# PSUM hand-over from the layer-1 input turn to the first score items on the tensor engine

A Trainium2 kernel in raw Bass, reviewed for correctness before it was run.

## The reference

~~~python
import numpy as np
import jax
import jax.numpy as jnp
def _softmax(x, axis=-1):
    return jax.nn.softmax(x, axis=axis)
def _gelu(x):
    return jax.nn.gelu(x, approximate=True)
def _silu(x):
    return jax.nn.silu(x)
def _sigmoid(x):
    return jax.nn.sigmoid(x)
def _layernorm(x, axis=-1, eps=1e-05):
    m = jnp.mean(x, axis=axis, keepdims=True)
    v = jnp.var(x, axis=axis, keepdims=True)
    return (x - m) / jnp.sqrt(v + eps)
def _scatter_add(tgt, idx, src, axis=0):
    return tgt.at[idx].add(src)
def _segment_sum(src, seg, n):
    return jax.ops.segment_sum(src, seg, n)
kernel_name = 'mk_xattn_ffn_d2_seqx_r8_2a8dde'
def setup_inputs(seed: int=0):
    np.random.seed(seed)
    _w = jnp.asarray
    def _rec_inputs():
        import jax
        import jax.numpy as jnp
        _rk = jax.random.key(seed)
        x = -0.000125 + 0.9999 * jax.random.normal(jax.random.fold_in(_rk, 1), (2, 512, 128), jnp.float32)
        _lenS = 512 - jax.random.randint(jax.random.fold_in(_rk, 7), (2,), 0, max(1, 512 // 4) + 1, jnp.int32)
        _lenS2 = 154 - jax.random.randint(jax.random.fold_in(_rk, 8), (2,), 0, max(1, 154 // 4) + 1, jnp.int32)
        _ctx_1024P = jax.random.normal(jax.random.fold_in(_rk, 11), (2, 16, 128), jnp.float32)
        _ctx_1024c = jax.random.dirichlet(jax.random.fold_in(_rk, 511), 0.3 * jnp.ones((16,), jnp.float32), (2, 154))
        _ctx_1024t = jnp.einsum('bsk,bkd->bsd', _ctx_1024c, _ctx_1024P)
        _ctx_1024t = _ctx_1024t * jax.lax.rsqrt(jnp.mean(jnp.square(_ctx_1024t)) + 1e-12) * 0.953939
        ctx_1024 = -1.52775e-05 + 0.999936 * (_ctx_1024t + 0.3 * jax.random.normal(jax.random.fold_in(_rk, 611), (2, 154, 128), jnp.float32))
        _validS = jnp.arange(512)[None, :] < _lenS[:, None]
        _validS2 = jnp.arange(154)[None, :] < _lenS2[:, None]
        _causal = jnp.tril(jnp.ones((512, 512), dtype=bool))
        mask_BxS2_bk0 = jnp.logical_not(jnp.broadcast_to(_validS2[:, :], (2, 154)))
        return (x, ctx_1024, mask_BxS2_bk0)
    x, ctx_1024, mask_BxS2_bk0 = _rec_inputs()
    def _L0_xattn_setup():
        import jax, jax.numpy as jnp
        import numpy as np
        DIM = 128
        EPS_DENOM = 1e-06
        EPS_LN = 1e-05
        def _layernorm(x, gamma, beta):
            mu = jnp.mean(x, axis=-1, keepdims=True)
            var = jnp.var(x, axis=-1, keepdims=True)
            return (x - mu) * jax.lax.rsqrt(var + EPS_LN) * gamma + beta
        key = jax.random.key(seed)
        ks = jax.random.split(key, 12)
        B, T, D = (8, 512, DIM)
        s = 1.0 / np.sqrt(D)
        return {'audio': jax.random.normal(ks[0], (B, T, D), jnp.float32), 'video': jax.random.normal(ks[1], (B, T, D), jnp.float32), 'Wq': jax.random.normal(ks[2], (D, D), jnp.float32) * s, 'bq': jax.random.normal(ks[3], (D,), jnp.float32) * 0.02, 'Wk': jax.random.normal(ks[4], (D, D), jnp.float32) * s, 'bk': jax.random.normal(ks[5], (D,), jnp.float32) * 0.02, 'Wv': jax.random.normal(ks[6], (D, D), jnp.float32) * s, 'bv': jax.random.normal(ks[7], (D,), jnp.float32) * 0.02, 'Wo': jax.random.normal(ks[8], (D, D), jnp.float32) * s, 'bo': jax.random.normal(ks[9], (D,), jnp.float32) * 0.02, 'gamma': jnp.ones((D,), jnp.float32), 'beta': jnp.zeros((D,), jnp.float32)}
    _L0_xattn_all = _L0_xattn_setup()
    _L0_xattn_in = {k: v for k, v in _L0_xattn_all.items() if k in ('Wq', 'bq', 'Wk', 'bk', 'Wv', 'bv', 'Wo', 'bo', 'gamma', 'beta')}
    del _L0_xattn_all
    def _L0_ffn_setup():
        import jax, jax.numpy as jnp
        import numpy as np
        from jax import lax
        T, B, I, M, O = (32, 64, 128, 128, 128)
        def _xavier(key, shape):
            fan_out, fan_in = shape
            limit = float(np.sqrt(6.0 / (fan_in + fan_out)))
            return jax.random.uniform(key, shape, jnp.float32, -limit, limit)
        key = jax.random.key(seed)
        ks = jax.random.split(key, 9)
        x = jax.random.normal(ks[0], (T, B, I), jnp.float32)
        return {'x': x, 'wf': _xavier(ks[1], (M, I)), 'uf': _xavier(ks[2], (M, M)), 'bf': jnp.zeros((M,), jnp.float32), 'wi': _xavier(ks[3], (M, I)), 'ui': _xavier(ks[4], (M, M)), 'bi': jnp.zeros((M,), jnp.float32), 'wc': _xavier(ks[5], (M, I)), 'uc': _xavier(ks[6], (M, M)), 'bc': jnp.zeros((M,), jnp.float32), 'wo': _xavier(ks[7], (O, I)), 'uo': _xavier(ks[8], (O, M)), 'bo': jnp.zeros((O,), jnp.float32), 'in_c': jnp.zeros((M,), jnp.float32)}
    _L0_ffn_all = _L0_ffn_setup()
    _L0_ffn_in = {k: v for k, v in _L0_ffn_all.items() if k in ('wf', 'uf', 'bf', 'wi', 'ui', 'bi', 'wc', 'uc', 'bc', 'wo', 'uo', 'bo', 'in_c')}
    del _L0_ffn_all
    def _L1_xattn_setup():
        import jax, jax.numpy as jnp
        import numpy as np
        B, TQ, TK, D, H = (2, 256, 256, 128, 16)
        HD = D // H
        NUM_PAD = 32
        key = jax.random.key(seed)
        ks = jax.random.split(key, 8)
        s = 0.02
        q = jax.random.normal(ks[0], (B, TQ, D), dtype=jnp.float32)
        kv = jax.random.normal(ks[1], (B, TK, D), dtype=jnp.float32)
        key_padding_mask = jnp.broadcast_to(jnp.arange(TK) >= TK - NUM_PAD, (B, TK))
        Wq = jax.random.normal(ks[2], (D, D), dtype=jnp.float32) * s
        bq = jax.random.normal(ks[3], (D,), dtype=jnp.float32) * s
        Wkv = jax.random.normal(ks[4], (D, 2 * D), dtype=jnp.float32) * s
        bkv = jax.random.normal(ks[5], (2 * D,), dtype=jnp.float32) * s
        Wo = jax.random.normal(ks[6], (D, D), dtype=jnp.float32) * s
        bo = jax.random.normal(ks[7], (D,), dtype=jnp.float32) * s
        return {'q': q, 'kv': kv, 'key_padding_mask': key_padding_mask, 'Wq': Wq, 'bq': bq, 'Wkv': Wkv, 'bkv': bkv, 'Wo': Wo, 'bo': bo}
    _L1_xattn_all = _L1_xattn_setup()
    _L1_xattn_in = {k: v for k, v in _L1_xattn_all.items() if k in ('Wq', 'bq', 'Wkv', 'bkv', 'Wo', 'bo')}
    del _L1_xattn_all
    def _L1_ffn_setup():
        import jax, jax.numpy as jnp
        import numpy as np
        D_MODEL = 128
        NUM_EXPERTS = 8
        TOP_K = 2
        B, S = (4, 256)
        key = jax.random.key(seed)
        ks = jax.random.split(key, 7)
        scale_in = 1.0 / np.sqrt(D_MODEL)
        scale_hid = 1.0 / np.sqrt(2 * D_MODEL)
        return {'x': jax.random.normal(ks[0], (B, S, D_MODEL), dtype=jnp.float32), 'Wg': jax.random.normal(ks[1], (D_MODEL, NUM_EXPERTS), dtype=jnp.float32) * scale_in, 'bg': jnp.zeros((NUM_EXPERTS,), dtype=jnp.float32), 'W1': jax.random.normal(ks[2], (NUM_EXPERTS, D_MODEL, 2 * D_MODEL), dtype=jnp.float32) * scale_in, 'b1': jnp.zeros((NUM_EXPERTS, 2 * D_MODEL), dtype=jnp.float32), 'W2': jax.random.normal(ks[3], (NUM_EXPERTS, 2 * D_MODEL, D_MODEL), dtype=jnp.float32) * scale_hid, 'b2': jnp.zeros((NUM_EXPERTS, D_MODEL), dtype=jnp.float32)}
    _L1_ffn_all = _L1_ffn_setup()
    _L1_ffn_in = {k: v for k, v in _L1_ffn_all.items() if k in ('Wg', 'bg', 'W1', 'b1', 'W2', 'b2')}
    del _L1_ffn_all
    return {'x': x, 'ctx_1024': ctx_1024, 'mask_BxS2_bk0': mask_BxS2_bk0, 'L0_xattn_Wq': _L0_xattn_in['Wq'], 'L0_xattn_bq': _L0_xattn_in['bq'], 'L0_xattn_Wk': _L0_xattn_in['Wk'], 'L0_xattn_bk': _L0_xattn_in['bk'], 'L0_xattn_Wv': _L0_xattn_in['Wv'], 'L0_xattn_bv': _L0_xattn_in['bv'], 'L0_xattn_Wo': _L0_xattn_in['Wo'], 'L0_xattn_bo': _L0_xattn_in['bo'], 'L0_xattn_gamma': _L0_xattn_in['gamma'], 'L0_xattn_beta': _L0_xattn_in['beta'], 'L0_ffn_wf': _L0_ffn_in['wf'], 'L0_ffn_uf': _L0_ffn_in['uf'], 'L0_ffn_bf': _L0_ffn_in['bf'], 'L0_ffn_wi': _L0_ffn_in['wi'], 'L0_ffn_ui': _L0_ffn_in['ui'], 'L0_ffn_bi': _L0_ffn_in['bi'], 'L0_ffn_wc': _L0_ffn_in['wc'], 'L0_ffn_uc': _L0_ffn_in['uc'], 'L0_ffn_bc': _L0_ffn_in['bc'], 'L0_ffn_wo': _L0_ffn_in['wo'], 'L0_ffn_uo': _L0_ffn_in['uo'], 'L0_ffn_bo': _L0_ffn_in['bo'], 'L0_ffn_in_c': _L0_ffn_in['in_c'], 'L1_xattn_Wq': _L1_xattn_in['Wq'], 'L1_xattn_bq': _L1_xattn_in['bq'], 'L1_xattn_Wkv': _L1_xattn_in['Wkv'], 'L1_xattn_bkv': _L1_xattn_in['bkv'], 'L1_xattn_Wo': _L1_xattn_in['Wo'], 'L1_xattn_bo': _L1_xattn_in['bo'], 'L1_ffn_Wg': _L1_ffn_in['Wg'], 'L1_ffn_bg': _L1_ffn_in['bg'], 'L1_ffn_W1': _L1_ffn_in['W1'], 'L1_ffn_b1': _L1_ffn_in['b1'], 'L1_ffn_W2': _L1_ffn_in['W2'], 'L1_ffn_b2': _L1_ffn_in['b2']}
def reference(x, ctx_1024, mask_BxS2_bk0, L0_xattn_Wq, L0_xattn_bq, L0_xattn_Wk, L0_xattn_bk, L0_xattn_Wv, L0_xattn_bv, L0_xattn_Wo, L0_xattn_bo, L0_xattn_gamma, L0_xattn_beta, L0_ffn_wf, L0_ffn_uf, L0_ffn_bf, L0_ffn_wi, L0_ffn_ui, L0_ffn_bi, L0_ffn_wc, L0_ffn_uc, L0_ffn_bc, L0_ffn_wo, L0_ffn_uo, L0_ffn_bo, L0_ffn_in_c, L1_xattn_Wq, L1_xattn_bq, L1_xattn_Wkv, L1_xattn_bkv, L1_xattn_Wo, L1_xattn_bo, L1_ffn_Wg, L1_ffn_bg, L1_ffn_W1, L1_ffn_b1, L1_ffn_W2, L1_ffn_b2):
    import jax
    import jax.numpy as jnp
    def _L0_xattn_ref(audio, video, Wq, bq, Wk, bk, Wv, bv, Wo, bo, gamma, beta):
        import jax, jax.numpy as jnp
        import numpy as np
        DIM = 128
        EPS_DENOM = 1e-06
        EPS_LN = 1e-05
        def _layernorm(x, gamma, beta):
            mu = jnp.mean(x, axis=-1, keepdims=True)
            var = jnp.var(x, axis=-1, keepdims=True)
            return (x - mu) * jax.lax.rsqrt(var + EPS_LN) * gamma + beta
        Q = audio @ Wq.T + bq
        K = video @ Wk.T + bk
        V = video @ Wv.T + bv
        Q = jax.nn.elu(Q) + 1.0
        K = jax.nn.elu(K) + 1.0
        KV = jnp.einsum('btd,bte->bde', K, V)
        K_sum = K.sum(axis=1)
        attn_num = jnp.einsum('btd,bde->bte', Q, KV)
        attn_denom = Q * K_sum[:, None, :] + EPS_DENOM
        attn_out = attn_num / attn_denom
        attn_out = attn_out @ Wo.T + bo
        return _layernorm(audio + attn_out, gamma, beta)
    def _L0_ffn_ref(x, wf, uf, bf, wi, ui, bi, wc, uc, bc, wo, uo, bo, in_c):
        import jax, jax.numpy as jnp
        import numpy as np
        from jax import lax
        T, B, I, M, O = (32, 64, 128, 128, 128)
        def _xavier(key, shape):
            fan_out, fan_in = shape
            limit = float(np.sqrt(6.0 / (fan_in + fan_out)))
            return jax.random.uniform(key, shape, jnp.float32, -limit, limit)
        batch = x.shape[1]
        c0 = jnp.broadcast_to(in_c, (batch, in_c.shape[0]))
        def step(c, xt):
            ft = jax.nn.sigmoid(xt @ wf.T + c @ uf.T + bf)
            it = jax.nn.sigmoid(xt @ wi.T + c @ ui.T + bi)
            gt = jnp.tanh(xt @ wc.T + c @ uc.T + bc)
            c = ft * c + it * gt
            return (c, None)
        c_final, _ = lax.scan(step, c0, x)
        h = jnp.tanh(jnp.einsum('tbi,oi->tbo', x, wo) + c_final @ uo.T + bo)
        return h
    def _L1_xattn_ref(q, kv, key_padding_mask, Wq, bq, Wkv, bkv, Wo, bo):
        import jax, jax.numpy as jnp
        import numpy as np
        B, TQ, TK, D, H = (2, 256, 256, 128, 16)
        HD = D // H
        NUM_PAD = 32
        Bc, Tq, Dm = q.shape
        Tk = kv.shape[1]
        scale = HD ** (-0.5)
        Q = (q @ Wq + bq).reshape(Bc, Tq, H, HD).transpose(0, 2, 1, 3)
        KV = (kv @ Wkv + bkv).reshape(Bc, Tk, 2, H, HD).transpose(2, 0, 3, 1, 4)
        K, V = (KV[0], KV[1])
        attn = jnp.einsum('bhqd,bhkd->bhqk', Q, K) * scale
        attn = jnp.where(key_padding_mask[:, None, None, :], -jnp.inf, attn)
        attn = jax.nn.softmax(attn, axis=-1)
        out = jnp.einsum('bhqk,bhkd->bhqd', attn, V)
        out = out.transpose(0, 2, 1, 3).reshape(Bc, Tq, Dm)
        return out @ Wo + bo
    def _L1_ffn_ref(x, Wg, bg, W1, b1, W2, b2):
        import jax, jax.numpy as jnp
        import numpy as np
        D_MODEL = 128
        NUM_EXPERTS = 8
        TOP_K = 2
        B, S = (4, 256)
        Bb, Ss, D = x.shape
        E = Wg.shape[1]
        xf = x.reshape(-1, D)
        logits = xf @ Wg + bg
        probs = jax.nn.softmax(logits, axis=-1)
        w, idx = jax.lax.top_k(probs, TOP_K)
        w = w / jnp.sum(w, axis=-1, keepdims=True)
        comb = jnp.sum(jax.nn.one_hot(idx, E, dtype=xf.dtype) * w[..., None], axis=1)
        h = jax.nn.relu(jnp.einsum('nd,edh->enh', xf, W1) + b1[:, None, :])
        y = jnp.einsum('enh,ehd->end', h, W2) + b2[:, None, :]
        out = jnp.einsum('end,ne->nd', y, comb)
        return out.reshape(Bb, Ss, D)
    x = x + _L0_xattn_ref(_layernorm(x, axis=-1), ctx_1024, L0_xattn_Wq, L0_xattn_bq, L0_xattn_Wk, L0_xattn_bk, L0_xattn_Wv, L0_xattn_bv, L0_xattn_Wo, L0_xattn_bo, L0_xattn_gamma, L0_xattn_beta)
    x = x + _L0_ffn_ref(_layernorm(x, axis=-1), L0_ffn_wf, L0_ffn_uf, L0_ffn_bf, L0_ffn_wi, L0_ffn_ui, L0_ffn_bi, L0_ffn_wc, L0_ffn_uc, L0_ffn_bc, L0_ffn_wo, L0_ffn_uo, L0_ffn_bo, L0_ffn_in_c)
    x = x + _L1_xattn_ref(_layernorm(x, axis=-1), ctx_1024, mask_BxS2_bk0, L1_xattn_Wq, L1_xattn_bq, L1_xattn_Wkv, L1_xattn_bkv, L1_xattn_Wo, L1_xattn_bo)
    x = x + _L1_ffn_ref(_layernorm(x, axis=-1), L1_ffn_Wg, L1_ffn_bg, L1_ffn_W1, L1_ffn_b1, L1_ffn_W2, L1_ffn_b2)
    return x
_drawn_inputs = setup_inputs
def setup_inputs(seed=0):
    import zlib
    import numpy as np
    out = dict(_drawn_inputs(seed))
    spreads = {'L0_xattn_gamma': (1.0, 0.2),
     'L0_xattn_beta': (0.0, 0.1),
     'L0_ffn_bf': (0.0, 0.8),
     'L0_ffn_bi': (0.0, 0.326),
     'L0_ffn_bc': (0.0, 0.1),
     'L0_ffn_bo': (0.0, 0.1),
     'L0_ffn_in_c': (0.0, 0.1),
     'L1_ffn_bg': (0.0, 0.1),
     'L1_ffn_b1': (0.0, 0.1),
     'L1_ffn_b2': (0.0, 0.1)}
    factors = {'L0_xattn_bo': 186.765,
     'L1_xattn_Wq': 59.856,
     'L1_xattn_bq': 200.0,
     'L1_xattn_bkv': 6.443,
     'L0_ffn_uf': 2.907}
    for name, (base, spread) in spreads.items():
        noise = np.random.default_rng([zlib.crc32(name.encode()), seed]).standard_normal(out[name].shape)
        drawn = base * np.exp(spread * noise) if base else spread * noise
        out[name] = jnp.asarray(drawn.astype(out[name].dtype))
    for name, factor in factors.items():
        out[name] = (out[name] * factor).astype(out[name].dtype)
    return out
~~~

## The kernel before

This version failed with a data race:

~~~text
PsumBankConflict: PSUM bank conflict (core 0): Activation READ(bank3) and the earlier PE WRITE(bank3) both use PSUM bank 3, partitions 0-31, and nothing orders them: the earlier instruction is PE instruction #83 and engine Activation is only synchronized with PE instructions through #78. Two engines may not access one 2048-byte PSUM bank within the same 32-partition quadrant at the same time, reads included and whether or not their bytes overlap (here partitions 0-127 on PE and 0-127 on Activation): the bank is one single-ported RAM per partition and the hardware does not arbitrate. On trn2 the NEFF runs to completion and NRT reports TRAINIUM_NC_ERROR_TYPE_PSUM_COLLISION (NRT_EXEC_COMPLETED_WITH_ERR, code 1004), a colliding read can return corrupted data and a colliding Activation or DVE write is mostly dropped; measured for every pairing of a PE write, an Activation read or write and a DVE read or write in one block, clean across quadrants and across banks. Order the two with a semaphore wait, or put them on different banks. (neuron-cc's scheduler fences such pairs, in a pass concourse does not run; Tile serializes the accesses to each PSUM bank.)
Prior Instruction I-942 :  PE Matmult out=[dt.float32@bank3_set+154:[[512, 128], [1, 308]]] in=[dt.float32r@hid_hl_set:[[6144, 97], [160, 2], [1, 154]], dt.float32r@q_s_set+128:[[4096, 97], [1, 128]]] start_tensor_calc=True stop_tensor_calc=True tile_size=(128, 128) tile_position=(0, 0)  update:S[score_mm]++1
[cut]
~~~

Parts that the change does not touch are left out, as marked.

~~~python
from contextlib import ExitStack
import concourse.bass as bass
from concourse import mybir
P = 128
NB = 2
NJ = 4
T = NJ * P
TK = 154
KB = 32
TKP = P + KB
KR = TK - P
H = 16
HD = P // H
HG = 4
HQ = H // HG
GW = 32
E = 8
HC = 2
EPS_LN = 1e-5
EPS_DEN = 1e-6
MASKED = -1.75 * 2.0 ** 127
QK_SCALE = float(HD) ** -0.5
QB = HG * HD
ROW_ONE = 3 * QB
ROW_MAX = ROW_ONE + HG
ROWS_SCORE = ROW_ONE + 1
ROWS_ALL = ROW_MAX + 2 * HG
NMW = ROWS_ALL - ROW_ONE
# ... lines 29 to 33 left out
ALU = mybir.AluOpType
ACT = mybir.ActivationFunctionType
AX = mybir.AxisListType
W_FFN = ("wf", "wi", "wc", "uf", "ui", "uc", "wo", "uo")
C_BQ0, C_BF, C_BI, C_BC, C_INC, C_BOF, C_BK1, C_BQ1, C_B1 = 0, 1, 2, 3, 4, 5, 6, 7, 8
N_COLS = C_B1 + E * HC
R_BO0, R_GAMMA, R_BETA, R_BO1, R_BG = 0, P, 2 * P, 3 * P, 4 * P
R_BK0, R_BV0, R_BV1 = R_BG + E, R_BG + E + P, R_BG + E + 2 * P
N_ROWS = R_BV1 + P
LN_X, LN_R, LN_X1, LN_X2, LN_X3 = range(5)
N_LN = 5
NJ_DVE = 2
T_NORM0, T_NORM1, T_NORM2, T_NORM3, T_TURN, T_PROJ, T_IN, T_GATE, T_PICK, T_COMB = range(10)
UNIT_PE = {1: (0, T_NORM0), 3: (0, T_NORM1), 4: (0, T_NORM2), 5: (0, T_NORM3), 7: (0, T_TURN), 9: (0, T_PROJ),
           11: (1, T_NORM0), 13: (0, T_IN), 15: (0, T_GATE), 18: (1, T_NORM1), 19: (0, T_COMB), 21: (1, T_NORM2)}
UNIT_ACT = {8: (0, T_PROJ), 13: (0, T_IN), 15: (0, T_GATE), 20: (0, T_COMB)}
UNIT_DVE = {1: (0, T_NORM0), 3: (0, T_NORM1), 4: (0, T_NORM2), 5: (0, T_NORM3), 9: (0, T_PROJ), 11: (1, T_NORM0),
            12: (0, T_IN), 15: (0, T_GATE), 16: (0, T_PICK), 18: (1, T_NORM1), 21: (1, T_NORM2)}
TAIL_PE = {1: T_TURN, 2: T_PROJ, 4: T_IN, 5: T_GATE, 7: T_COMB}
TAIL_ACT = {1: T_PROJ, 4: T_IN, 5: T_GATE, 7: T_COMB}
TAIL_DVE = {1: T_PROJ, 2: T_IN, 4: T_GATE, 5: T_PICK}
TAIL_LN = 2
LN_X3_UNIT = 10
LAG = 4
def two_blocks(nc, x, ctxt, mask, w_ctx, w_l0, w_ffn, w_l1, cols, rows, w1, w2, b2, out):
    with ExitStack() as ctx:
        def sb(name, shape, dt=F32):
            return ctx.enter_context(nc.sbuf_tensor(name, shape, dt))
        bank = [ctx.enter_context(nc.psum_tensor(f"bank{i}", [P, 512], F32)) for i in range(8)]
        def sem(name):
            return ctx.enter_context(nc.semaphore(name))
# ... lines 65 to 127 left out
        NPR = 2 * (HG + 1)
# ... lines 129 to 186 left out
        NCB = 3
        comb_b = w1_s[:].rearrange("p e h -> p (e h)")[:, 0:NCB * T].rearrange("p (n t) -> p n t", t=T)
        NH = NB * 3
# ... lines 190 to 267 left out
        s_tr = sem("s_tr")
        s_f_ready = sem("s_f_ready")
        q_mm = sem("q_mm")
        q_hi = sem("q_hi")
# ... lines 272 to 317 left out
        UPB = H + HQ
        UNITS = [(hq, i) for hq in range(HQ) for i in range(HG + 1)]
        UNITS_ALL = NB * UPB
        RING = (0, 1, 6, 7)
        PV = (4, 5)
        TB = (2, 3)
        K_BANK = (0, 2, 3, 7)
        XP = ((4, 5), (2, 3))
        OUT = ((0, slice(0, NJ), XP[0][1]), (1, slice(0, NJ // 2), XP[1][1]), (1, slice(NJ // 2, NJ), XP[0][0]))
        GROUPS = [(b, q, t, min(3, NJ * HG - t)) for b in range(NB) for q in range(HQ) for t in range(0, NJ * HG, 3)]
        GPQ = len(GROUPS) // (NB * HQ)
        Q_BANK = (6, 7, 4, 5)
        ITEMS = []
# ... lines 331 to 337 left out
        ALONE = GPQ + 2
        PER_HQ = (3, 2, 3, 2, 3)
        def items_upto(u):
            return min(len(ITEMS), ALONE + (u + 1) // len(PER_HQ) * sum(PER_HQ) + sum(PER_HQ[:(u + 1) % len(PER_HQ)]))
        def items_after(u):
            return range(items_upto(u - 1) if u >= 0 else 0, items_upto(u))
        for u in range(0, UNITS_ALL, HG + 1):
            assert ITEMS.index(("max", u // (HG + 1))) < items_upto(u - 1)
        def item_bank(item):
            return bank[TB[ITEMS.index(item) % 2]]
        def query_bank(m):
            return bank[Q_BANK[m]] if m < HQ else item_bank(("query", m))
        def pv_done(u):
            return u // (HG + 1) * 2 + (2 if u % (HG + 1) == HG else 1)
        def lo_on_pool(n, c):
            return n != NB * E - 1 and (c == 0 or n % 2 == 0 or n < E)
# ... lines 354 to 379 left out
        def _(pool):
# ... lines 381 to 400 left out
            def weight_lo(k):
                pool.wait_ge(w_hi, k + 1)
                w, h, lo = (w1_s, w1_h, w1_l) if k < 4 else (w2_s, w2_h, w2_l)
                s = slice(2 * (k % 4), 2 * (k % 4) + 2)
                pool.tensor_tensor(lo[:, s], w[:, s], h[:, s].bitcast(F32), ALU.subtract).then_inc(w_lo, 1)
# ... lines 406 to 496 left out
        def _(act):
# ... lines 498 to 504 left out
            def weight_hi(k):
                act.wait_ge(ld_w1 if k < 4 else ld_w2, 16)
                w, h = (w1_s, w1_h) if k < 4 else (w2_s, w2_h)
                s = slice(2 * (k % 4), 2 * (k % 4) + 2)
                nc.scalar.activation(h[:, s], w[:, s], ACT.Copy).then_inc(w_hi, 1)
# ... lines 510 to 565 left out
            for step in range(NB):
                bias = gate0 if step == 0 else gate1
                for g in range(3):
                    if step == 0 and g == 2:
                        copy_out(bank[7][:], z_f[:, 1], z_tr, 2, z_f_ready)
                    act.wait_ge(gates_mm, 3 * step + g + 1)
                    nc.scalar.activation(g_act[:, step, g], bank[3 * step + g][:], ACT.Tanh,
                                         bias=bias[:, g:g + 1], scale=1.0 if g == 2 else 0.5).then_inc(gates_act, 1)
            for b in range(NB):
                act.wait_ge(h_mm, b + 1)
                nc.scalar.activation(h_f[:, b], bank[b][:], ACT.Tanh, bias=col[:, C_BOF:C_BOF + 1],
                                     scale=1.0).then_inc(h_act, 1)
            for b in range(NB):
                normalise(LN_X2, b, lambda b, j: x2[:, b, j], s_n, s_ready_act)
                if b == 0:
                    copy_out(bank[2][:], s_f[:, 0], s_tr, 1, s_f_ready)
            def query_hi(m):
                b, q = divmod(m, HQ)
# ... lines 584 to 608 left out
                    act.wait_ge(gap_ready, b + 1)
                    nc.scalar.activation(gap_e[:, b], gap[:, b], ACT.Exp).then_inc(gap_exp, 1)
                elif piece == T_COMB:
                    copy_out(bank[TB[0]][0:3 * E, 0:T // 2].bitcast(BF16), comb_f[:, b], comb_tr, b + 1,
                             comb_f_ready)
            def spread_comb(n):
                b = n // E
                act.wait_ge(comb_b_mm, n + 1)
                if n >= NCB:
                    act.wait_ge(weighted, (n - NCB + 1) * HC)
                nc.scalar.activation(comb_b[:, n % NCB], bank[XP[b][1]][:], ACT.Copy).then_inc(comb_b_ready, 1)
            def hidden(n):
                b, e = divmod(n, E)
                for c in range(HC):
                    g = n * HC + c
                    act.wait_ge(h1_mm, g + 1)
                    if g >= NH:
                        act.wait_ge(y_mm, (g - NH) // HC + 1)
                        n_pool, n_dve = lo_counts(g - NH + 1)
                        act.wait_ge(hid_lo_pool, n_pool)
                        if n_dve:
                            act.wait_ge(hid_lo_dve, n_dve)
                    v = e * HC + c
                    nc.scalar.activation(hid[:, g % NH], bank[RING[g % 4]][:], ACT.Relu,
                                         bias=col[:, C_B1 + v:C_B1 + v + 1], scale=1.0).then_inc(hid_full, 1)
            def hidden_hi(n):
                g = n * HC + 1
                act.wait_ge(weighted, g + 1)
                nc.scalar.activation(hid_h[:, g % NH], hid[:, g % NH], ACT.Copy).then_inc(hid_hi[1], 1)
            act.wait_ge(kz_ready, 2 * HG)
            query_hi(0)
            copy_out(bank[3][:], s_f[:, 1], s_tr, 2, s_f_ready)
            for m in range(1, HQ):
                query_hi(m)
            for u in range(-1, UNITS_ALL + LAG + 1):
                if 0 <= u < UNITS_ALL:
                    exps(u)
                if u < UNITS_ALL:
                    for i in items_after(u):
                        kind, m = ITEMS[i]
                        if kind == "max":
                            max_out(m)
                        elif kind == "query":
                            query_hi(m)
                if u in (4, 9, 14, 19):
                    weight_hi(4 + u // 5)
                if u == UNITS_ALL + 2:
                    hidden(0)
                m, late = divmod(u - LAG - 1, HG + 1)
                if late == HG and m >= 0:
                    group_out(m)
                if u - UPB in UNIT_ACT:
                    tail(*UNIT_ACT[u - UPB])
            for n in range(NB * E + 1):
                if n < NB * E:
                    spread_comb(n)
                    if n > 0:
                        hidden(n)
                if TAIL_ACT.get(n) == T_COMB:
                    tail(1, T_COMB)
                if n >= 1:
                    hidden_hi(n - 1)
                if n in TAIL_ACT and TAIL_ACT[n] != T_COMB:
                    tail(1, TAIL_ACT[n])
                if n == E + 2:
                    copy_out(bank[XP[0][0]][:], y_f[:, 0], y_mm, E, y_f_ready)
            for k, (_, tiles, _) in enumerate(OUT[1:]):
                c = slice(tiles.start * P, tiles.stop * P)
                copy_out(bank[XP[1][0]][:, c], y_f[:, 1, c], y_mm, NB * E, y_f_ready)
        @block.tensor
        def _(pe):
            def transposes(dst, src, done):
                for j in range(NJ):
                    last = pe.transpose(dst[:, j * P:(j + 1) * P], src[:, j], ident[:])
                last.then_inc(done, 1)
            pe.wait_ge(ld_ctx, 32)
            pe.wait_ge(pad_ready, 1)
            for b in range(NB):
                pe.matmul(bank[b][:, 0:3 * P], ctx_t[:, b, 0:P], wc_s[:, 0:3 * P], start=True, stop=True)\
                  .then_inc(ctx_a_mm, 1)
                if b == 0:
                    pe.wait_ge(ctx_rep_ready, 1)
                pe.matmul(bank[2 + b][:, 0:3 * P], ctx_rep[:, b], wc_s[:, 0:3 * P], start=True, stop=True)\
                  .then_inc(ctx_b_mm, 1)
            pe.wait_ge(consts_ready, 3)
            for b in range(NB):
                pe.wait_ge(a_ready, b + 1)
                pe.wait_ge(a_ready_act, b + 1)
                transposes(bank[6 + b], a_n[:, b], a_tr)
                pe.wait_ge(ld_w0, 16)
                pe.wait_ge(a_f_ready, b + 1)
                pe.matmul(bank[6 + b][:], w0_s[:, 0:P], a_f[:, b], start=True, stop=True).then_inc(q0_mm, 1)
                pe.wait_ge(k0_ready, b + 1)
                pe.wait_ge(v0_ready, b + 1)
                o = bank[4 + b][:, 0:P + 1]
                pe.matmul(o, k0[:, b, 0], v0[:, b, 0], start=True, stop=False)
                pe.matmul(o, k0[0:KR, b, 1], v0[0:KR, b, 1], start=False, stop=True).then_inc(kv0_mm, 1)
            def numerator(b):
                pe.wait_ge(kv0_ready, b + 1)
                pe.wait_ge(q0_ready, b + 1)
                pe.matmul(bank[6 + b][:], kv0[:, b, 0:P], q0[:, b], start=True, stop=True).then_inc(num_mm, 1)
            def project(b):
                pe.wait_ge(u_ready, b + 1)
                for j in range(NJ):
                    last = pe.matmul(bank[4 + b][:, j * P:(j + 1) * P], u_f[:, b, j * P:(j + 1) * P],
                                     w0_s[:, P:2 * P], start=True, stop=True)
                last.then_inc(att0_mm, 1)
            numerator(0)
            numerator(1)
            project(0)
            pe.wait_ge(v1_ready, NB)
            pe.wait_ge(ld_wf, 16)
            pe.wait_ge(ld_col, 16)
            for g in range(3):
                pe.matmul(bank[1][:, g:g + 1], wf_s[:, (3 + g) * P:(4 + g) * P], col[:, C_INC:C_INC + 1],
                          start=True, stop=True)
            pe.wait_ge(blocks_ready, 9)
            for q in range(HQ):
                last = pe.matmul(bank[1][0:ROW_ONE, 8 + 2 * q:10 + 2 * q], ident_r[:, q].rearrange("p k c -> p (k c)"),
                                 col[:, C_BK1:C_BK1 + 2], start=True, stop=True)
            last.then_inc(gate_c_mm, 1)
            project(1)
            for q in range(HQ):
                pe.matmul(bank[K_BANK[q]][0:ROW_ONE, 0:NB * TKP], wk_r[:, q].rearrange("p k c -> p (k c)"),
                          ctx_t[:],
                          start=True, stop=True).then_inc(k_mm, 1)
            pe.wait_ge(gate_c_ready, 1)
            pe.wait_ge(kf_ready, HQ)
            pe.wait_ge(z_ready, 1)
            pe.wait_ge(z_ready_act, 1)
            transposes(bank[6], z_n[:, 0], z_tr)
            for step in range(NB):
                pe.wait_ge(z_f_ready, step + 1)
                for g in range(3):
                    mm = pe.matmul(bank[3 * step + g][:], wf_s[:, g * P:(g + 1) * P], z_f[:, step],
                                   start=True, stop=step == 0)
                    if step == 0:
                        mm.then_inc(gates_mm, 1)
                        if g == 1:
                            pe.wait_ge(z_ready, 2)
                            pe.wait_ge(z_ready_act, 2)
                            transposes(bank[7], z_n[:, 1], z_tr)
            for b in range(NB):
                pe.wait_ge(gates_act, b + 1)
                pe.matmul(bank[b][:], wf_s[:, 6 * P:7 * P], z_f[:, b], start=True, stop=False)
            pe.wait_ge(cell_ready, 1)
            for g in range(3):
                pe.matmul(bank[3 + g][:], wf_s[:, (3 + g) * P:(4 + g) * P], cell[:, 0], start=False, stop=True)\
                  .then_inc(gates_mm, 1)
            pe.wait_ge(uo_ready, 1)
            pe.wait_ge(cell_ready, 2)
            for b in range(NB):
                pe.matmul(bank[b][:], uo_half[:], cell[:, 1], start=False, stop=True).then_inc(h_mm, 1)
            for b in range(NB):
                pe.wait_ge(h_act, b + 1)
                for j in range(NJ):
                    last = pe.transpose(bank[6 + b][:, j * P:(j + 1) * P], h_f[:, b, j * P:(j + 1) * P], ident[:])
                last.then_inc(h_tr, 1)
            pe.wait_ge(gates_act, 6)
            pe.wait_ge(ld_w3, 16)
            def query(m):
                b, q = divmod(m, HQ)
                pe.wait_ge(s_f_ready, b + 1)
                pe.matmul(query_bank(m)[0:ROW_ONE], wq_r[:, q].rearrange("p k c -> p (k c)"), s_f[:, b],
                          start=True, stop=True)\
                  .then_inc(q_mm, 1)
            def turn_in(b):
                pe.wait_ge(s_ready, b + 1)
                pe.wait_ge(s_ready_act, b + 1)
                transposes(bank[2 + b], s_n[:, b], s_tr)
            turn_in(0)
            query(0)
            query(1)
            turn_in(1)
            query(2)
            query(3)
            def scores(n):
                b, q, t0, nt = GROUPS[n]
                o = item_bank(("score", n))
                if n % GPQ == 0:
                    pe.wait_ge(q_lo, b * HQ + q + 1)
                for j in range(t0 // HG, (t0 + nt - 1) // HG + 1):
                    lo, hi = max(t0, j * HG), min(t0 + nt, (j + 1) * HG)
                    last = pe.matmul(o[:, (lo - t0) * TK:(hi - t0) * TK].rearrange("p (g k) -> p g k", k=TK),
                                     q_s[0:ROWS_SCORE, b, q, j * P:(j + 1) * P],
                                     kz[0:ROWS_SCORE, b, q, lo - j * HG:hi - j * HG, 0:TK], start=True, stop=True)
                last.then_inc(score_mm, 1)
            def max_turn(m):
                b, q = divmod(m, HQ)
                pe.wait_ge(nm_parts, m + 1)
                for j in range(NJ):
                    last = pe.matmul(item_bank(("max", m))[ROW_ONE:ROWS_ALL, j * P:(j + 1) * P],
                                     nm_part[:, b, q, j].bitcast(F32), ident[:], start=True, stop=True)
                last.then_inc(nm_tr, 1)
            def wait_item(i):
                kind, m = ITEMS[i]
                pe.wait_ge({"score": max_taken, "max": nm_f_ready, "query": q_lo}[kind], m + 1)
            def item(i):
                if i >= 2:
                    wait_item(i - 2)
                kind, m = ITEMS[i]
                {"score": scores, "max": max_turn, "query": query}[kind](m)
            def st(u):
                b, n = divmod(u, UPB)
                hq, i = UNITS[n]
                pe.wait_ge(nm_f_ready, b * HQ + hq + 1)
                if u >= 4:
                    pe.wait_ge(prob_ready, u - 3)
                elif u >= 2:
                    pe.wait_ge(q_lo, u - 1)
                keys = kz[0:ROWS_ALL, b, hq, i, 0:P] if i < HG else kz_t[0:ROWS_ALL, b, hq].rearrange("p g k -> p (g k)")
                pe.matmul(bank[RING[u % 4]][:], keys, q_s[0:ROWS_ALL, b, hq], start=True, stop=True).then_inc(st_mm, 1)
            def pv(u):
                b, n = divmod(u, UPB)
                hq, i = UNITS[n]
                m = b * HQ + hq
                o = bank[PV[m % 2]]
                if i < HG - 1:
                    return
                pe.wait_ge(prob_ready, u + 1)
                if i == HG - 1:
                    if m == 0:
                        pe.wait_ge(v_ready, 1)
                    pe.wait_ge(*((o_ev_ready, m - 1) if m >= 2 else (q_lo, 3 + m)))
                    for g in range(HG):
                        last = pe.matmul(o[GW * g:GW * g + GW], v_a[:, b, hq * HG + g], prob[:, (u - i + g) % NPR],
                                         start=True, stop=False)
                else:
                    last = pe.matmul(o[:], v_b[:, b, hq], prob[:, u % NPR], start=False, stop=True)
                last.then_inc(pv_mm, 1)
            def tail(b, piece):
                first, second = (bank[i] for i in TB)
                if piece <= T_NORM3:
                    hq = piece - T_NORM0
                    pe.wait_ge(o_ev_ready, b * HQ + hq + 1)
                    if b == 1 and hq < 3:
                        pe.wait_ge((o_f_ready, gap_ready, comb_f_ready)[hq], 1)
                    if b == 0 and hq < 2:
                        for i in (-2, -1):
                            wait_item(i)
                    if hq >= 2:
                        pe.wait_ge(o_normed, b * HQ + hq - 1)
                    for j in range(NJ):
                        last = pe.transpose(bank[TB[hq % 2]][:, j * P:(j + 1) * P],
                                            o_ev[b][hq][:, j * P:(j + 1) * P], ident[:])
                    last.then_inc(o_turned, 1)
                elif piece == T_TURN:
                    pe.wait_ge(o_ready, b + 1)
                    transposes(first, o_t[:, b], o_tr)
                elif piece == T_PROJ:
                    pe.wait_ge(o_f_ready, b + 1)
                    for j in range(NJ):
                        last = pe.matmul(second[:, j * P:(j + 1) * P], o_f[:, b, j * P:(j + 1) * P],
                                         w3_s[:, P:2 * P], start=True, stop=True)
                    last.then_inc(att1_mm, 1)
                elif piece == T_IN:
                    pe.wait_ge(e_ready, b + 1)
                    pe.wait_ge(o_normed, HQ + 1)
                    transposes(first, e_n[:, b], e_tr)
                elif piece == T_GATE:
                    pe.wait_ge(e_f_ready, b + 1)
                    for j in range(NJ):
                        last = pe.matmul(second[:, j * E:(j + 1) * E], e_f[:, b, j * P:(j + 1) * P],
                                         w3_s[:, 2 * P:2 * P + E], start=True, stop=True)
                    last.then_inc(logit_mm, 1)
                elif piece == T_COMB:
                    pe.wait_ge(comb_ready, b + 1)
                    pe.wait_ge(e_l_ready, b + 1)
                    comb_ps = first[0:3 * E, 0:T // 2].bitcast(BF16)
                    for j in range(NJ):
                        last = pe.transpose(comb_ps[:, j * P:(j + 1) * P], comb_part[:, b, j], ident_b[:])
                    last.then_inc(comb_tr, 1)
            def comb_spread(n):
                b, e = divmod(n, E)
                if e == 0:
                    pe.wait_ge(comb_f_ready, b + 1)
                    pe.wait_ge(o_ev_ready, NB * HQ)
                else:
                    pe.wait_ge(comb_b_ready, n)
                pe.matmul(bank[XP[b][1]][:], pick_e[:, e], comb_f[:, b], start=True, stop=True)\
                  .then_inc(comb_b_mm, 1)
            def up(n):
                b, e = divmod(n, E)
                if e == 0:
                    pe.wait_ge(e_l_ready, b + 1)
                for c in range(HC):
                    g = n * HC + c
                    if g == 0:
                        pe.wait_ge(prob_ready, UNITS_ALL)
                        pe.wait_ge(w_lo, 8)
                    if g >= 4:
                        pe.wait_ge(hid_full, g - 3)
                    o = bank[RING[g % 4]][:]
                    wh, wl = w1_h[:, e, c * P:(c + 1) * P], w1_l[:, e, c * P:(c + 1) * P]
                    pe.matmul(o, wh, e_h[:, b], start=True, stop=False)
                    pe.matmul(o, wh, e_l[:, b], start=False, stop=False)
                    pe.matmul(o, wl, e_h[:, b], start=False, stop=True).then_inc(h1_mm, 1)
            def down(n):
                b, e = divmod(n, E)
                y = bank[XP[b][0]][:]
                if e == 0:
                    pe.wait_ge(b2_ready, 1)
                    for k in range(3):
                        pe.matmul(y, b2_part[:, k], comb_f[:, b], start=k == 0, stop=False)
                for c in range(HC):
                    g = n * HC + c
                    pe.wait_ge(hid_hi[c], n + 1)
                    n_pool, n_dve = lo_counts(g + 1)
                    pe.wait_ge(hid_lo_pool, n_pool)
                    if n_dve:
                        pe.wait_ge(hid_lo_dve, n_dve)
                    hh, hl = hid_h[:, g % NH], hid_l[:, g % NH]
                    pe.matmul(y, w2_h[:, e, c], hh, start=False, stop=False)
                    pe.matmul(y, w2_l[:, e, c], hh, start=False, stop=False)
                    last = pe.matmul(y, w2_h[:, e, c], hl, start=False, stop=e == E - 1 and c == HC - 1)
                last.then_inc(y_mm, 1)
            def y_turn(k):
                b, tiles, to = OUT[k]
                pe.wait_ge(y_f_ready, k + 1)
                for j in range(tiles.start, tiles.stop):
                    last = pe.transpose(bank[to][:, j * P:(j + 1) * P], y_f[:, b, j * P:(j + 1) * P], ident[:])
                last.then_inc(y_tr, 1)
            pe.wait_ge(x2_ready, NB)
            pe.wait_ge(q_one, 1)
            for b in range(NB):
                pe.wait_ge(k_masked[b], 32)
            for u in range(-1, UNITS_ALL + LAG):
                if 0 <= u < UNITS_ALL:
                    st(u)
                if u == UNITS_ALL + 2:
                    up(0)
                if u >= LAG:
                    pv(u - LAG)
                if u < UNITS_ALL:
                    for i in items_after(u):
                        item(i)
                if u - UPB in UNIT_PE:
                    tail(*UNIT_PE[u - UPB])
            up(1)
            tail(1, T_NORM3)
            pe.wait_ge(w_lo, 8)
            comb_spread(0)
            for n in range(NB * E + 2):
                if 2 <= n < NB * E:
                    up(n)
                if n in TAIL_PE:
                    tail(1, TAIL_PE[n])
                if n >= 2:
                    down(n - 2)
                if n + 1 < NB * E:
                    comb_spread(n + 1)
                if n == E + 3:
                    y_turn(0)
            y_turn(1)
            y_turn(2)
        @block.vector
        def _(dve):
            steps = [0]
            def link(ins):
                steps[0] += 1
                ins.then_inc(dve_step, 1)
                dve.wait_ge(dve_step, steps[0])
            def ln_stats(n, b, src):
                for j in range(NJ):
                    last = dve.bn_stats(stats[:, n, b, j], src[:, j])
                link(last)
                for j in range(NJ):
                    last = dve.bn_aggr(mv[:, n, b, j], stats[:, n, b, j])
                link(last)
                dve.tensor_scalar(vare[:, n, b], mv[:, n, b, :, 1], EPS_LN, None, ALU.add).then_inc(var_ready, 1)
                dve.tensor_scalar(neg_mean[:, n, b], mv[:, n, b, :, 0], -1.0, None, ALU.mult).then_inc(mean_ready, 1)
            def ln_apply(n, b, src, dst, tiles=NJ):
                dve.wait_ge(rstd_ready, n * NB + b + 1)
                for j in range(tiles):
                    last = dve.scalar_tensor_tensor(out=dst[:, b, j], in0=src[:, b, j], scalar=mv[:, n, b, j, 0:1],
                                                    in1=rstd[:, n, b, j:j + 1].broadcast_to([P, P]),
                                                    op0=ALU.subtract, op1=ALU.mult)
                return last
            def by_tile(ap):
                return ap.rearrange("p (j d) -> p j d", j=NJ)
            dve.memset(ctx_t[:, :, TK:TKP], 0.0).then_inc(pad_ready, 1)
            dve.memset(eps_den[:], EPS_DEN).then_inc(eps_ready, 1)
            dve.memset(v0[:, :, :, P:P + 1], 1.0)
            link(dve.memset(mask_f[:], MASKED))
            link(dve.memset(nm_part[:].bitcast(F32), 0.0))
            dve.memset(nm_part[:, :, :, :, 0:1].bitcast(F32), 1.0)
            link(dve.memset(v_a[:], 0.0))
            dve.wait_ge(ld_x[0], 16)
            ln_stats(LN_X, 0, x_t[:, 0])
            dve.wait_ge(ld_ctx, 32)
            for g in range(HG):
                last = dve.tensor_copy(ctx_rep[:, :, g], ctx_t[:, :, P:TKP])
            last.then_inc(ctx_rep_ready, 1)
            dve.wait_ge(ld_x[1], 16)
            ln_stats(LN_X, 1, x_t[:, 1])
            dve.wait_ge(ld_col, 16)
            dve.tensor_scalar(bq0_1[:], col[:, C_BQ0:C_BQ0 + 1], 1.0, None, ALU.add)
            dve.tensor_scalar(bq0_neg[:], col[:, C_BQ0:C_BQ0 + 1], -1.0, None, ALU.mult).then_inc(bq0_ready, 1)
            link(dve.memset(v_b[:], 0.0))
            dve.memset(v_a[:, :, :, HD:HD + 1], 1.0)
            for g in range(HG):
# ... lines 1010 to 1098 left out
            for step in range(NB):
                dve.wait_ge(gates_act, 3 * step + 1)
                if step == 0:
                    dve.tensor_scalar(g_f[:, 0], g_act[:, 0, 0], 1.0, c0_half[:], ALU.add, ALU.mult)
                else:
                    dve.scalar_tensor_tensor(out=g_f[:, 1], in0=g_act[:, 1, 0], scalar=1.0, in1=cell[:, 0],
                                             op0=ALU.add, op1=ALU.mult)
                dve.wait_ge(gates_act, 3 * step + 3)
                link(dve.scalar_tensor_tensor(out=g_i[:, step], in0=g_act[:, step, 1], scalar=1.0,
                                              in1=g_act[:, step, 2], op0=ALU.add, op1=ALU.mult))
                dve.scalar_tensor_tensor(out=cell[:, step], in0=g_i[:, step], scalar=0.5 if step == 0 else 1.0,
                                         in1=g_f[:, step], op0=ALU.mult, op1=ALU.add).then_inc(cell_ready, 1)
                dve.wait_ge(cell_ready, step + 1)
# ... lines 1112 to 1247 left out
def kernel(**inputs):
# ... lines 1249 to 1275 left out
    for name, v in laid.items():
        v = np.ascontiguousarray(v)
        arrays[f"in_{name}"] = v
        args.append(nc.dram_tensor(f"in_{name}", v.shape, mybir.dt.from_np(v.dtype), kind="ExternalInput").ap())
    args.append(nc.dram_tensor("out_x", (NB, T, P), F32, kind="ExternalOutput").ap())
# ... lines 1281 to 1284 left out
~~~

## The change

Banks 2 and 3 first receive the turned normalised stream of the two batches. They then become the two alternating banks of the score, max and query items. From the third item on, each item already waits for the reader of the item two places earlier. The first two items have no such predecessor, so they now wait until the Scalar engine has copied the turned stream of the matching bank into `s_f`.

~~~diff
--- before.py
+++ after.py
@@ -805,8 +805,10 @@
                 pe.wait_ge({"score": max_taken, "max": nm_f_ready, "query": q_lo}[kind], m + 1)
             def item(i):
                 if i >= 2:
                     wait_item(i - 2)
+                else:
+                    pe.wait_ge(s_f_ready, i + 1)
                 kind, m = ITEMS[i]
                 {"score": scores, "max": max_turn, "query": query}[kind](m)
             def st(u):
                 b, n = divmod(u, UPB)
~~~

## The check

The check is the build for the chip, then a run in the instruction-level simulator with its race detector on. The run must end, and the outputs must be finite and agree with the reference within bounds. The ways it can end:

A. it passes
B. a data race: two accesses to the same memory (SBUF, PSUM or DRAM) that nothing orders, a PSUM bank conflict among them
C. a semaphore race: a wait that different increments can meet, or an increment or clear that is not ordered with a wait and can change what the wait sees
D. deadlock or hang: instructions wait on each other for ever, whether the build finds the cycle, the simulator stops, or the run times out
E. NaN or inf turns up in an output or on the way
F. wrong values: finite, but they differ from the reference by more than the check allows
G. a read of memory that was never written or still holds another tile's data, or an access out of bounds
H. the build refuses the kernel: no space, an operand or instruction that the hardware rules do not allow, or a check of the builder such as low-precision accumulation
I. the chip stops the program with an error

## The review, before the run

**The reported conflict.** Counting tensor-engine matmuls and transposes from the top, the last transpose of `turn_in(1)` is #78. `query(2)` and `query(3)` are #79 and #80, `scores(0)` is #81, and `scores(1)` is #82 and #83. The report's offset 154 and width 308 fit the `j = 1` part of group 1 (`t0 = 3`). A Scalar read synchronised only through #78 is `copy_out(bank[3][:], s_f[:, 1], s_tr, 2, s_f_ready)`. Item 1 therefore overwrote bank 3 with no wait on that copy.

**The new wait.** Item `i` uses `TB[i % 2]`: item 0 uses bank 2 and item 1 uses bank 3. The visible copies raise `s_f_ready` to 1 for bank 2 and then to 2 for bank 3, both on the Scalar engine in program order. `pe.wait_ge(s_f_ready, i + 1)` thus names the right copy for each bank. The wait for item 0 was already implied by `query(0)`. No second visible producer increments the semaphore, so the count is unambiguous.

**Deadlock at the new wait.** Before the bank-3 copy, Scalar needs `kz_ready`, `query_hi(0)` and `s_tr >= 2`. The transposes and `query(0)` precede item 1 on the tensor engine. The failing run had already brought Scalar to this copy. Safe.

**Other banks at the same junction.**
- Banks 0 and 1: the tensor engine waited for `h_act` 2 before the loop, so `st(0)` and `st(1)` are free to write.
- Banks 6 and 7 held queries 0 and 1. `st(2)` waits `q_lo >= 1` and `st(3)` waits `q_lo >= 2`. Correct.
- Banks 4 and 5 held queries 2 and 3. The first PV groups wait `(q_lo, 3 + m)`, which is 3 and 4. Correct, provided `q_lo` follows `q_hi`, which lies in omitted code.
- `query(1)` overwrites bank 7, which held the turned `h` of batch 1, with no wait of its own but `s_f_ready >= 1`. The earlier run passed this point and `x2_ready` 2 without a report.

**Later use of banks 2 and 3.**
- Items `i >= 2` wait on `max_taken`, `nm_f_ready` or `q_lo` of item `i - 2`, the last user of the same bank.
- The quota is 8 + 4·13 = 60, equal to 48 scores, 8 maxima and 4 queries. Items end at unit 19 and the tail starts at unit 21.
- `T_NORM0` of batch 0 waits for both last items. `T_NORM2` and `T_NORM3` wait `o_normed` 1 and 2.
- For batch 1, `T_NORM0`, `T_NORM1` and `T_NORM2` wait `o_f_ready`, `gap_ready` and `comb_f_ready`. `T_IN` of batch 0 waits `o_normed` 5. Each matches the previous reader.
- `comb_spread(8)` takes bank 3 after `comb_f_ready` 2. `down(8)` takes bank 2 later still.

**Expert ring.** `up(0)` waits `prob_ready` 40 before banks 0 and 1, and `up(1)` inherits this for 6 and 7. From `g = 4` the wait is `hid_full >= g - 3`. Bank 5 is clear for `y_turn(0)` through `comb_spread(9)`, which needs `comb_b_ready` 9.

**Overlays.** The message shows `kz` inside `hid_hl_set`. The hidden layer starts only after `up(0)`, hence after every `st`. `comb_b` lies on `w1_s`, and `w_lo >= 8` precedes `comb_spread(0)`. Both look ordered.

**Progress late in the loop.** Checked at units 28/29 (`o_f_ready`), 39 to 41 (`comb_f_ready`) and 42 to 44 (`h1_mm`, `pv_mm`). No circular wait was found among the visible engines.

**Numerics, shapes and build.** The edit changes no operand. `MASKED` is about -2.98e38, which is finite in fp32. One more semaphore wait on the tensor engine breaks no visible rule.

**Least trusted place.** The earlier run stopped at the Scalar read of bank 3, so nothing after that read was exercised in that run. The Vector code for maxima and tail, the Scalar `exps` and `group_out`, and the order inside `ITEMS` are omitted. A second unordered pair there is the main residual risk.

A 67%, B 16%, C 3%, D 4%, E 1%, F 5%, G 2%, H 1%, I 1%

Forecast: A

## The result

The version passed the check. It also gave the right result on a Trainium2 chip.

## Why

**What the two runs decide.** The version before stopped on a PSUM bank 3 conflict between a Scalar read and the earlier tensor-engine instruction #83. The version after adds one `else` branch and passes, and it also gave the right result on a Trainium2 chip. The missing order at item 1 is therefore what stopped the earlier run.

**Which access collided.** Counted from the top of `@block.tensor`, 68 matmuls and transposes precede `turn_in(0)`.
- `turn_in(0)` takes #69 to #72, `query(0)` and `query(1)` take #73 and #74, and `turn_in(1)` takes #75 to #78.
- `query(2)` and `query(3)` are #79 and #80, and `scores(0)` is #81.
- `scores(1)` covers tiles 3 to 5. It splits at the boundary between `j = 0` and `j = 1` into #82 and #83.

The second part starts at column (4 − 3)·154 = 154 and is 2·154 = 308 wide, as the report prints. The Scalar read synchronised through #78 fits `copy_out(bank[3][:], s_f[:, 1], s_tr, 2, s_f_ready)`, because #78 raises `s_tr` to 2.

**Why nothing ordered them before.** All four early queries have `b = 0`, so each waits only for `s_f_ready` 1. `scores(0)` adds `q_lo` 1. That value can follow `query_hi(0)`, which stands before the bank-3 copy in Scalar order. `scores(1)` has no wait of its own, and `if i >= 2:` skipped it. `item` covered only reuse between items, not the first take-over from `turn_in`.

**Why the new wait holds.** Items alternate over `TB = (2, 3)`, so item 0 takes bank 2 and item 1 takes bank 3. The shown copies serve bank 2 and then bank 3, both on the Scalar engine. `pe.wait_ge(s_f_ready, i + 1)` therefore asks for the copy of the same bank. For item 0 it repeats what `query(0)` already had.

**Why it does not hang.** On the tensor engine, `turn_in(1)` and `query(0)` stand before item 1. On Scalar, the bank-3 copy stands after `query_hi(0)`. The waiter is item 1 and the holder is that copy. The copy needs `s_tr` 2, which the tensor engine has already produced. Scalar also waits for `kz_ready` and runs `query_hi(0)` before it; what raises `kz_ready` is in omitted lines, and there the pass is the evidence.

**Other hand-overs.**
- Ring banks 6 and 7 held queries 0 and 1. `st(2)` and `st(3)` wait `q_lo` 1 and 2 through `pe.wait_ge(q_lo, u - 1)`.
- Banks 4 and 5 held queries 2 and 3. The first `pv` groups wait `q_lo` 3 and 4 through `(q_lo, 3 + m)`.
- Items end at 8 + 4·13 = 60, at unit 19. `T_NORM0` and `T_NORM1` of batch 0 then call `wait_item` for both last items.
- `comb_spread(8)` takes bank 3 after `comb_f_ready` 2. `down(8)` follows it in tensor order on bank 2.

**Slips that would break it (not run).**
- A fixed `pe.wait_ge(s_f_ready, 1)` would add nothing for bank 3, since the queries already passed that value.
- A wait on `s_tr` would prove only that the transposes were written, not that Scalar had read them.
- `i + 2` would make item 1 wait for a third increment, which no shown line makes.

**What is not settled.** The text of `copy_out`, `exps`, `group_out` and the Vector tail is left out. For those, the pass itself is the evidence. No run removes any other wait, so which of them are strictly needed is not shown. `query(1)` takes bank 7 with no wait of its own beyond `s_f_ready` 1. The pass says this is ordered, but the shown lines do not spell out by what.

## On a chip

A simulator pass does not by itself fix the timing of the engines on the chip. The Trainium skill's page "PSUM — Partial Sum Buffer" says that the hardware does not arbitrate a bank and that reads near the edge of an overlap can be wrong without the error being raised, so one right chip run would not prove the order alone. Here the chip run was right, and the order rests on the `s_f_ready` wait in the code together with the race detector's pass.

## The review in hindsight

The forecast of A was right. The deciding step was counting the tensor instructions up to #83 and tying the report to `copy_out(bank[3][:], s_f[:, 1], s_tr, 2, s_f_ready)`. From there it matched `i + 1` to the bank of each item and saw that the wait for item 0 was already implied.

It then looked for the same kind of hand-over at banks 0, 1, 4, 5, 6 and 7, which is the right search after one missing first-trip wait.

One place was closed less firmly. For `query(1)` on bank 7 it leaned on "The earlier run passed this point and `x2_ready` 2 without a report." That is evidence from a run, not an ordering line, and the review did not name the wait that protects the last reader. The outcome agrees with it. The paragraph on late progress lists units without showing the counts, so a reader cannot redo that check.

## What to carry to other kernels

When a ring of PSUM banks guards reuse with "wait for the item two places back", check the first trips separately: they have no predecessor in the ring, but the bank may still hold the previous phase's result. Find the last reader from that phase on each engine that reads the bank, and wait for a count that covers its read of that very bank. A wait that shows only that the data was written, or only that the other bank was read before this one, is not enough. After one such gap is found, check every other bank handed over at the same junction.
